# A change to a kernel

A Trainium2 kernel in raw Bass. Each change is traced through the code before it is run; then its result is given, and at the end why.

## The inputs

From the reference program:

~~~python
kernel_name = 'mk_gnn_resnorm_d2_gnn_r8_6c83c0'
~~~

The reference program's inputs, by name, type and shape:

~~~text
x: float32 [1250, 768]
src: int32 [20000]
dst: int32 [20000]
edge_type_3: int32 [20000]
L0_gnn_W: float32 [768, 768]
L0_gnn_b: float32 [768]
L1_gnn_W1: float32 [3, 768, 768]
L1_gnn_q1: float32 [768, 4]
L1_gnn_k1: float32 [768, 4]
L1_gnn_b1: float32 [768]
L1_gnn_W2: float32 [3, 768, 768]
L1_gnn_q2: float32 [768, 1]
L1_gnn_k2: float32 [768, 1]
L1_gnn_b2: float32 [768]
~~~

## The kernel

This version passes the check below. Parts that the changes do not touch are left out, as marked.

~~~python
from contextlib import ExitStack
import concourse.bass as bass
from concourse import mybir
F32 = mybir.dt.float32
F32R = mybir.dt.float32r
BF16 = mybir.dt.bfloat16
F16 = mybir.dt.float16
I32 = mybir.dt.int32
U16 = mybir.dt.uint16
ALU = mybir.AluOpType
ACT = mybir.ActivationFunctionType
AX = mybir.AxisListType
# ... lines 13 to 16 left out
D = 768
# ... lines 18 to 20 left out
P = 125
NT = N // P
CH = 128
FC = D // CH
FW = D // 2
# ... lines 26 to 63 left out
def ring_of_rows(high, low, width):
    halves = [a[:].rearrange("p c n -> p (c n)")[:, 0:QR // 2 * 4 * width].bitcast(F32).rearrange("p (s d) -> p s d", d=width)
              for a in (high, low)]
    def quad(q):
        return halves[q % QR // 2][:, q % 2 * 4:q % 2 * 4 + 4]
    return quad
def front(kit, keep, lists, x, src_t, dst_t, ety_t, dst, w0, b0, w1, q1, k1, wqk1, d_w1, w2, q2, k2, wqk2, d_gap, d_dl, d_x1, xH, xL):
    nc, sem = kit.nc, kit.sem
    ident = keep["ident"]
    edge_row, slot_dst, rel_hot, empty, pair_tile = lists
    with ExitStack() as ctx:
        def sb(name, shape, dt):
            return ctx.enter_context(nc.sbuf_tensor(f"fr_{name}", shape, dt))
        def S(name):
            return sem(f"fr_{name}")
        HC = WCOLS // 2
        V = 2 * H1
        WT = P // WIN
        CG = 2 * P
        UNITS = R * FC
# ... lines 84 to 89 stand in the diff
        idf = sb("idf", [P, 3, ET], F32)
        quot = sb("quot", [P, 3, ET], F32)
        row_key, col_key = sb("row_key", [P, ET], F32), sb("col_key", [P, ET], F32)
        keys = sb("keys", [P, 5 * ET], F32)
        key, local, pos, hi, lo = (keys[:, i * ET:(i + 1) * ET] for i in range(5))
        bias = keys[:, 0:D]
        tile = quot[:, 2]
        span = sb("span", [NG, 2], F32)
        spans = sb("spans", [NW, 2, NG], F32)
        step_no = sb("step_no", [NW, 2, NG], F32)
        win_span = sb("win_span", [NW, 2], F32)
        inside = sb("inside", [NW, NG], F32)
        dump = sb("dump", [NW, NG], F32)
        bounds = sb("bounds", [NW, 4], F32)
        brow = sb("brow", [1, NW, 4], F32)
        table = sb("table", [1, NW, 2], I32)
        io_col = sb("io_col", [P, WCOLS], F16)
        win_off = sb("win_off", [P, NW], F32)
        zeros = sb("zeros", [P, CH], BF16)
        identb = sb("identb", [P, P], BF16)
        big = sb("big", [P, 1], F32)
        io_f, io = sb("io_f", [CH, NCH], F32), sb("io", [CH, NCH], F16)
        tri, ones = sb("tri", [P, P], F32), sb("ones", [P, P], F32)
        total, pairs, ends, base, one10 = (sb(n, [P, NT], F32) for n in ("total", "pairs", "ends", "base", "one10"))
# ... lines 114 to 137 left out
        h0 = sb("h0", [P, NT, D], F32)
        starts = h0[:].rearrange("p t d -> p (t d)")[:, 0:NT * ET // 2].bitcast(BF16).rearrange("p (t c) -> p t c", c=ET)
        deg_hot = h0[:].rearrange("p t d -> p (t d)")[:, NT * ET // 2:NT * ET // 2 + DB * P].bitcast(BF16)\
            .rearrange("p (a c n) -> p a c n", a=2, n=P)
        T0 = NT * ET // 2 + DB * P
        tile_hot = h0[:].rearrange("p t d -> p (t d)")[:, T0:T0 + NT * ET // 2].bitcast(BF16).rearrange("p (c t) -> p c t", t=NT)
        passed = row_hot[0:1].rearrange("p k s n -> p (k s n)")[:, 0:NPAIR * (NT - 1)].rearrange("p (n t) -> p n t", t=NT - 1)
        degT = sb("degT", [NT, P], F32)
        deg, dinv = sb("deg", [P, NT], F32), sb("dinv", [P, NT], F32)
        raw = sb("raw", [CH, RG, D], F32)
# ... lines 148 to 158 left out
        ps = ctx.enter_context(nc.psum_tensor("fr_ps", [CH, 8, 512], F32))
        d_w0 = kit.dram("fr_d_w0", (D, D), F32)
        d_span = kit.dram("fr_d_span", (2, NG), F32)
        d_bounds = kit.dram("fr_d_bounds", (NW, 4), F32)
        ids_in, dst_in, iotas, chain, span_made, span_out, span_in, bounds_made, bounds_out, bounds_in, table_ready = (
            S("ids_in"), S("dst_in"), S("iotas"), S("chain"), S("span_made"), S("span_out"), S("span_in"), S("bounds_made"),
            S("bounds_out"), S("bounds_in"), S("table_ready"))
        lo_iota, tri_zero, tri_made, ones_made, starts_set = (
            S("lo_iota"), S("tri_zero"), S("tri_made"), S("ones_made"), S("starts_set"))
        raw_in = [S(f"raw_in{i}") for i in range(RG)]
        w0_copied = S("w0_copied")
        w0_in, qk1_in, qk2_in, bias_in, w2_in = S("w0_in"), S("qk1_in"), S("qk2_in"), S("bias_in"), S("w2_in")
        res_in = [S(f"res_in{i}") for i in range(2)]
        made, ident_ready, identb_ready, gap_filled = S("made"), S("ident"), S("identb"), S("gap_filled")
        x_turned, x_copied = S("x_turned"), S("x_copied")
        tile_hot_made, deg_hot_made, deg_used, deg_done, degT_copied, degT_turned, deg_made, root_deg, dinv_made = (
            S("tile_hot"), S("deg_hot"), S("deg_used"), S("deg_done"), S("degT_copied"), S("degT_turned"), S("deg_made"),
            S("root_deg"), S("dinv_made"))
        total_made, sums_done, base_made, lo_made, hi_made, list_used, list_done = (
            S("total_made"), S("sums_done"), S("base_made"), S("lo_made"), S("hi_made"), S("list_used"), S("list_done"))
# ... lines 179 to 185 stand in the diff
        step_free, hot_ready, window_done, window_copied = S("step_free"), S("hot_ready"), S("window_done"), S("window_copied")
        gap_turned, gaps_made = S("gap_turned"), S("gaps_made")
        gap_out = [S(f"gap_out{i}") for i in range(GR)]
        a_made, agg_done, taken, var_ready, root_done, normed, turned, turned_copied, xh_made, xl_made = (
            S("a_made"), S("agg_done"), S("taken"), S("var_ready"), S("root_done"), S("normed"), S("turned"), S("turned_copied"),
            S("xh_made"), S("xl_made"))
        out_done = [S(f"out_done{i}") for i in range(VR)]
        block = ctx.enter_context(nc.Block())
        WHY = "the table is clamped to these bounds where it is made"
        def x_rows(i):
            return i * CH, min(CH, N - i * CH)
        def w2_window(w):
            n, k = w // WT, w % WT
            return 2 * (n - 1) + k // 3 if k in (1, 4) and 1 <= n <= UNITS // 2 else None
        def window_range(w, engine):
            _, (first, end) = nc.values_load_multi_w_load_instructions(
                table[0:1, w:w + 1], engines=[engine], min_val=0, max_val=NG,
                skip_runtime_bounds_check_because=WHY)
            first = nc.s_assert_within(first, 0, NG - 1, skip_runtime_bounds_check_because=WHY)
            end = nc.s_assert_within(end, 1, NG, skip_runtime_bounds_check_because=WHY)
            return first, end
        @block.sync
        def _(sp):
            def load(e):
                o = e - RG
                if NT > o >= 0:
                    sp.wait_ge(x_turned, o + 1)
                elif o >= NT:
                    sp.wait_ge(w_turned, o - NT + 1)
                    sp.wait_ge(s_low, o - NT + 1)
                s = e % RG
                if e < NT:
                    n0, nn = x_rows(e)
                    sp.dma_start(raw[0:nn, s], x[n0:n0 + nn, :]).then_inc(raw_in[s], 16)
                else:
                    r, c = (e - NT) // FC, (e - NT) % FC
                    sp.dma_start(raw[:, s], w1[r, c * CH:(c + 1) * CH, :]).then_inc(raw_in[s], 16)
# ... lines 223 to 235 left out
                for p0, pn in PARTS:
                    sp.dma_start(res[p0:p0 + pn, n % 2], x[n * P + p0:n * P + p0 + pn, :]).then_inc(res_in[n % 2], 16)
            def x1_out(n):
                sp.wait_ge(normed, n + 1)
                for p0, pn in PARTS:
                    sp.dma_start(d_x1[n * P + p0:n * P + p0 + pn, :], v_sb[p0:p0 + pn, n % VR]).then_inc(out_done[n % VR], 16)
            for i, a in enumerate((src_t, dst_t, ety_t)):
                sp.dma_start(ids[:, i, :], a).then_inc(ids_in, 16)
            for e in range(RG):
                load(e)
            sp.dma_start(step_dst, dst.rearrange("(p n) -> p n", p=NG)).then_inc(dst_in, 16)
            for e in range(RG, NT):
                load(e)
            sp.dma_start(d_w0, w0).then_inc(w0_copied, 16)
            sp.wait_ge(w0_copied, 16)
            for h in range(2):
                sp.dma_start(w0s[:, 3 * h:3 * h + 3], d_w0[h * 3 * CH:(h + 1) * 3 * CH, :].rearrange("(c p) f -> p c f", p=CH))\
                  .then_inc(w0_in, 16)
            sp.wait_ge(span_made, 2)
            for m in range(2):
                sp.dma_start(d_span[m].rearrange("(p o) -> p o", o=1), span[:, m:m + 1]).then_inc(span_out, 16)
# ... lines 257 to 266 stand in the diff
            sp.dma_start(brow[:], d_bounds.rearrange("(o w) f -> o w f", o=1)).then_inc(bounds_in, 16)
            for u in range(UNITS):
                split_out(u)
                if u + RG < UNITS:
                    load(NT + u + RG)
            sp.wait_ge(w_turned, UNITS)
            for n in range(2):
                residual(n)
            load_w2(0)
            sp.wait_ge(h0_done, 2 * NT)
            for i, a in enumerate((q2, k2)):
                sp.dma_start(qk2[:, i, :], a.rearrange("n o -> o n").to_broadcast([CH, D])).then_inc(qk2_in, 16)
            sp.wait_ge(list_used, ET // LB)
            sp.dma_start(bias, b0.rearrange("(o n) -> o n", o=1).to_broadcast([P, D])).then_inc(bias_in, 16)
            sp.wait_ge(dst_copied, 1)
            sp.dma_start(d_dl.rearrange("(a c n) -> c a n", a=2, n=CH), dT[:]).then_inc(dst_out, 16)
            for n in range(NT):
                for r in range(R):
                    q = n * R + r
                    sp.wait_ge(gaps_made, q + 1)
                    sp.dma_start(d_gap[n, r], gap_rows[:, q % GR]).then_inc(gap_out[q % GR], 16)
# ... lines 288 to 303 left out
        def _(pool):
            def iota(out, pattern, base, mult):
                return pool.iota(out, pattern, base=base, channel_multiplier=mult, allow_small_or_imprecise_dtypes=True)
            pool.memset(ident[:], 0.0).then_inc(made, 1)
            pool.wait_ge(made, 1)
            pool.affine_select(out=ident[:], in_=ident[:], compare_op=ALU.not_equal, fill=1.0, base=0,
                               pattern=[[-1, CH]], channel_multiplier=1).then_inc(ident_ready, 1)
            iota(io_f[:], [[1, NCH]], 0, 0).then_inc(lo_iota, 1)
            iota(io_colf, [[1, WCOLS]], 0, 0).then_inc(iotas, 1)
            iota(step_no[:, 0, :], [[1, NG]], 1, 0).then_inc(iotas, 1)
            iota(step_no[:, 1, :], [[-1, NG]], NG, 0).then_inc(iotas, 1)
            iota(win_span[:], [[WIN - 1, 2]], 0, WIN).then_inc(iotas, 1)
            iota(win_off[:], [[WCOLS, NW]], 0, 0).then_inc(iotas, 1)
            pool.memset(zeros[:], 0.0).then_inc(iotas, 1)
            pool.memset(big[:], -NO_EDGE).then_inc(iotas, 1)
            pool.memset(starts, 1.0).then_inc(starts_set, 1)
            pool.wait_ge(starts_set, 1)
            pool.memset(starts[:, :, 0:1], 0.0).then_inc(starts_set, 1)
            pool.memset(tri[:], 0.0).then_inc(tri_zero, 1)
            pool.wait_ge(tri_zero, 1)
            pool.affine_select(out=tri[:], in_=tri[:], compare_op=ALU.is_ge, fill=1.0, base=0, pattern=[[-1, P]],
# ... lines 325 to 330 stand in the diff
            pool.wait_ge(h0_done, 2 * NT)
            for n in range(NT):
                pool.wait_ge(xh_made, n + 1)
                pool.tensor_tensor(xL[:, :, n * P:(n + 1) * P], x1f[:, n % 2], xH[:, :, n * P:(n + 1) * P].bitcast(F32), ALU.subtract)\
                    .then_inc(xl_made, 1)
        @block.vector
        def _(v):
            n_links = [0]
            def link(ins):
                n_links[0] += 1
                ins.then_inc(chain, 1)
                v.wait_ge(chain, n_links[0])
            def rounded(out, in_, scale, shift):
                link(v.tensor_scalar(out, in_, scale, shift, ALU.mult, ALU.add))
                link(v.tensor_scalar(out, out, INTEGERS, None, ALU.add))
                link(v.tensor_scalar(out, out, -INTEGERS, None, ALU.add))
            def deg_hots(b):
                if b >= 2:
                    v.wait_ge(deg_used, b - 1)
                i_p = io[0:P, 0:P].rearrange("p (o n) -> p o n", o=1).to_broadcast([P, DB, P])
                k = local[:, b * DB:(b + 1) * DB].rearrange("p (t o) -> p t o", o=1).to_broadcast([P, DB, P])
                v.tensor_tensor(deg_hot[:, b % 2], i_p, k, ALU.is_equal).then_inc(deg_hot_made, 1)
            def list_hots(b):
# ... lines 354 to 358 left out
                for c in range(b * LB, (b + 1) * LB):
                    for a, val in enumerate((idf[:, 0], key)):
                        v.tensor_scalar(hi_val[:, c % (LR * LB), a], io[0:P], hi[:, c:c + 1], val[:, c:c + 1], ALU.is_equal, ALU.mult)\
                         .then_inc(hi_made, 1)
            def split_low(u):
# ... lines 364 to 367 left out
                v.tensor_tensor(sL[:, u % 2], raw[:, e % RG], sH[:, u % 2].bitcast(F32), ALU.subtract).then_inc(s_low, 1)
            def sum_w2(u):
# ... lines 370 to 373 left out
                for a in range(2):
                    if 2 * u + a:
                        v.wait_ge(w2_summed, 2 * u + a)
                    v.tensor_tensor_reduce(prod, w2_raw, qk2[:, a], 1.0, 0.0, ALU.mult, ALU.add,
                                           wqk2[:, c, a, 0, r:r + 1]).then_inc(w2_summed, 1)
            def set_bounds():
# ... lines 380 to 382 left out
                link(v.scalar_tensor_tensor(out=inside[:], in0=spans[:, 1, :], scalar=win_span[:, 0:1], in1=dump[:],
                                            op0=ALU.is_ge, op1=ALU.mult))
                link(v.tensor_tensor_reduce(dump[:], inside[:], step_no[:, 1, :], 1.0, 0.0, ALU.mult, ALU.max, bounds[:, 2:3]))
                link(v.tensor_tensor_reduce(dump[:], inside[:], step_no[:, 0, :], 1.0, 1.0, ALU.mult, ALU.max, bounds[:, 1:2]))
                link(v.tensor_scalar(bounds[:, 0:1], bounds[:, 2:3], -1.0, float(NG), ALU.mult, ALU.add))
# ... lines 388 to 400 left out
            for i, (k, d) in enumerate(((0, P), (1, WIN), (1, P))):
                link(v.tensor_scalar(quot[:, i], idf[:, k], 1.0 / d, 0.5 / d - 0.5, ALU.mult, ALU.add))
            link(v.tensor_scalar(quot[:], quot[:], INTEGERS, None, ALU.add))
            link(v.tensor_scalar(quot[:], quot[:], -INTEGERS, None, ALU.add))
            link(v.scalar_tensor_tensor(out=local, in0=tile, scalar=-float(P), in1=idf[:, 1], op0=ALU.mult, op1=ALU.add))
# ... lines 406 to 409 left out
            v.wait_ge(starts_set, 2)
            link(v.tensor_tensor_scan(run_f, starts.rearrange("p t c -> p (t c)"), in_tile_f, 0.0, ALU.mult, ALU.add))
            v.tensor_copy(total[:], run[:, :, ET - 1]).then_inc(total_made, 1)
            for b in range(ET // DB):
                deg_hots(b)
                if b == 1:
                    v.wait_ge(dst_in, 16)
                    link(v.tensor_copy(step_dstf, step_dst))
                    v.tensor_reduce(span[:, 0:1], step_dstf, AX.X, ALU.min).then_inc(span_made, 1)
                    v.tensor_reduce(span[:, 1:2], step_dstf, AX.X, ALU.max).then_inc(span_made, 1)
            link(v.scalar_tensor_tensor(out=key, in0=idf[:, 2], scalar=float(CH), in1=local, op0=ALU.mult, op1=ALU.add))
            link(v.tensor_scalar(key, key, 1.0, None, ALU.add))
            v.scalar_tensor_tensor(out=row_key[:], in0=quot[:, 0], scalar=-float(P), in1=idf[:, 0],
                                   op0=ALU.mult, op1=ALU.add)
            link(v.scalar_tensor_tensor(out=col_key[:], in0=quot[:, 1], scalar=float(WCOLS - WIN), in1=idf[:, 1],
                                        op0=ALU.mult, op1=ALU.add))
            link(v.scalar_tensor_tensor(out=quot[:, 0], in0=idf[:, 2], scalar=float(NT), in1=quot[:, 0],
                                        op0=ALU.mult, op1=ALU.add))
            link(v.scalar_tensor_tensor(out=col_key[:], in0=quot[:, 0], scalar=float(WIN), in1=col_key[:],
                                        op0=ALU.mult, op1=ALU.add))
# ... lines 430 to 440 stand in the diff
            v.wait_ge(root_deg, 1)
            v.reciprocal(dinv[:], deg[:]).then_inc(dinv_made, 1)
            link(v.tensor_tensor(run, run, in_tile, ALU.mult))
            link(v.tensor_reduce(pos, run.rearrange("p t c -> p c t"), AX.X, ALU.add))
            link(v.tensor_scalar(pos, pos, -1.0, None, ALU.add))
            rounded(hi, pos, 1.0 / CH, 0.5 / CH - 0.5)
            link(v.scalar_tensor_tensor(out=lo, in0=hi, scalar=-float(CH), in1=pos, op0=ALU.mult, op1=ALU.add))
            for b in range(ET // LB):
                list_hots(b)
                if 1 <= b <= UNITS:
                    split_low(b - 1)
                if b == 2:
                    set_bounds()
                if b == 10:
                    set_table()
            link(v.tensor_tensor(passed, io_f[0:1, 0:NPAIR].rearrange("o (p t) -> o p t", t=1).to_broadcast([1, NPAIR, NT - 1]),
                                 ends[0:1, 0:NT - 1].rearrange("o (p t) -> o p t", p=1).to_broadcast([1, NPAIR, NT - 1]), ALU.is_ge))
            link(v.tensor_reduce(pair_f[:], passed, AX.X, ALU.add))
            link(v.tensor_copy(pair_tile[:], pair_f[:]))
            steps = v.alloc_register("steps_made")
# ... lines 461 to 476 left out
            def take(n):
# ... lines 478 to 483 left out
                for hf in range(2):
                    cols = slice(hf * FW, (hf + 1) * FW)
                    v.scalar_tensor_tensor(out=v_sb[:, n % VR, cols], in0=ps[0:P, 6 + hf, 0:FW], scalar=dinv[:, n:n + 1],
                                           in1=bias[:, cols], op0=ALU.mult, op1=ALU.add).then_inc(taken, 1)
# ... lines 488 to 498 left out
            def variance(n):
# ... lines 500 to 503 left out
                for hf in range(2):
                    link(v.bn_stats(stats[:, n % 2, hf], v_sb[:, n % VR, hf * FW:(hf + 1) * FW]))
                link(v.bn_aggr(mv[:, n % 2], stats[:, n % 2].rearrange("p a b -> p (a b)")))
                v.tensor_scalar(rstd[:, n % 2], mv[:, n % 2, 1:2], LN_EPS, None, ALU.add).then_inc(var_ready, 1)
            def norm(n):
# ... lines 509 to 511 left out
                v.tensor_scalar(vt, vt, mv[:, n % 2, 0:1], rstd[:, n % 2], ALU.subtract, ALU.mult).then_inc(normed, 1)
            def unpack():
# ... lines 514 to 518 left out
                rounded(s_rel, s_key, 1.0 / CH, 0.5 / CH - 0.5)
                v.scalar_tensor_tensor(out=slot_dst[:], in0=s_rel, scalar=-float(CH), in1=s_key, op0=ALU.mult, op1=ALU.add)\
                 .then_inc(dst_made, 1)
            def unpack_rows():
                v.wait_ge(dst_made, 1)
                link(v.scalar_tensor_tensor(out=s_row, in0=s_rel, scalar=float(N), in1=s_src, op0=ALU.mult, op1=ALU.add))
                v.tensor_copy(edge_row[:], s_row).then_inc(unpacked, 1)
                v.tensor_scalar(empty[:], slot_dst[:], 0.0, NO_EDGE, ALU.is_equal, ALU.mult).then_inc(unpacked, 1)
# ... lines 527 to 543 left out
                    if k == 1 and n >= 2:
                        take(n - 2)
                    if k == 2 and n >= 2:
                        variance(n - 2)
                    if k == 3 and n >= 2:
                        norm(n - 2)
                    if w2_window(w) is not None:
                        sum_w2(w2_window(w))
        @block.scalar
        def _(act):
            def split_high(u):
                e = NT + u
                act.wait_ge(raw_in[e % RG], 16 * (e // RG + 1))
                if u >= 2:
                    act.wait_ge(s_out[u % 2], 32 * (u // 2))
                act.activation(sH[:, u % 2], raw[:, e % RG], ACT.Copy).then_inc(s_high, 1)
            def copy_wT(u):
                act.wait_ge(w_turned, u + 1)
                if u >= 2:
                    act.wait_ge(w_product, u - 1)
                b = 2 * (u % 2)
# ... lines 565 to 576 stand in the diff
                if k == 0 and g >= 2:
                    act.wait_ge(a_made, 2 * (g - 1))
                    act.wait_ge(gap_turned, 2 * R * (g - 1))
                for h in range(2):
                    us = slice(h * U // 2, (h + 1) * U // 2)
                    act.activation(C[:, g % 2, us, k * WIN:(k + 1) * WIN],
                                   ps[:, 2 * (w % 2) + h, 0:HC].rearrange("p (u d) -> p u d", d=WIN),
                                   ACT.Copy).then_inc(window_copied, 1)
            def make_gap(n, r):
                q = n * R + r
                act.wait_ge(gap_turned, q + 1)
                if q == 0:
                    act.wait_ge(gap_filled, 1)
                    act.wait_ge(iotas, 7)
                if q >= GR:
                    act.wait_ge(gap_out[q % GR], 16 * (q // GR))
                act.activation(gap_rows[0:P, q % GR].rearrange("p (a b n) -> p a b n", a=2, n=P),
                               ps[0:P, 4:6].bitcast(BF16)[:, :, 0:5 * (P + 1)]
                               .rearrange("p a (b n) -> p a b n", n=P + 1)[:, :, :, 0:P].bitcast(U16),
                               ACT.Relu, bias=big[:], scale=NO_EDGE).then_inc(gaps_made, 1)
            def copy_x1(n):
                act.wait_ge(turned, n + 1)
                if n >= 2:
                    act.wait_ge(xl_made, n - 1)
                else:
                    act.wait_ge(s_out[n], 32 * UNITS // 2)
                act.activation(x1f[:, n % 2].rearrange("p (a c) n -> p a c n", a=2),
                               ps[:, 4:6, 0:3 * P].rearrange("p a (c n) -> p a c n", n=P), ACT.Copy).then_inc(turned_copied, 1)
                act.wait_ge(turned_copied, n + 1)
                act.activation(xH[:, :, n * P:(n + 1) * P], x1f[:, n % 2], ACT.Copy).then_inc(xh_made, 1)
            act.wait_ge(ident_ready, 1)
            act.activation(identb[:], ident[0:P, 0:P], ACT.Copy).then_inc(identb_ready, 1)
            for i in range(NT):
                n0, nn = x_rows(i)
                b = 2 * (i % 2)
                act.wait_ge(x_turned, i + 1)
# ... lines 613 to 628 stand in the diff
            act.activation(wqk1[:].rearrange("p c a h r -> p r c (a h)"),
                           ps[:, 7, 0:UNITS * V].rearrange("p (r c v) -> p r c v", r=R, c=FC), ACT.Copy).then_inc(wqk1_copied, 1)
            for n in range(NT + 2):
                for k in range(WT):
                    if n < NT:
                        copy_window(n * WT + k)
                    if n * WT + k == 1:
                        act.wait_ge(dst_turned, 1)
                        act.activation(dT[:], ps[0:NPAIR, 4, 0:2 * CH].rearrange("p (a n) -> p a n", a=2), ACT.Copy)\
                           .then_inc(dst_copied, 1)
                    if 1 <= n <= NT and k < R:
                        make_gap(n - 1, k)
                    if k == 2 and n >= 2:
                        act.wait_ge(var_ready, n - 1)
                        act.activation(rstd[:, n % 2], rstd[:, n % 2], ACT.Sqrt).then_inc(root_done, 1)
                    if k == 4 and n >= 2:
                        copy_x1(n - 2)
        @block.tensor
        def _(pe):
            def turn_x(i):
                n0, nn = x_rows(i)
                b = 2 * (i % 2)
                pe.wait_ge(raw_in[i % RG], 16 * (i // RG + 1))
                if i >= 2:
                    pe.wait_ge(x_copied, i - 1)
                for c in range(FC):
                    tr = pe.transpose(ps[:, b + c // 3, (c % 3) * CH:(c % 3) * CH + nn],
# ... lines 656 to 662 stand in the diff
                    mm = pe.matmul(ps[0:P, 4 + k % 2, 0:FW], xT[:, c, j * P:(j + 1) * P], w0s[:, c, hf * FW:(hf + 1) * FW],
                                   start=(c == 0), stop=(c == FC - 1))
                mm.then_inc(h0_done, 1)
            def turn_w(u):
                e = NT + u
                b = 2 * (u % 2)
                pe.wait_ge(raw_in[e % RG], 16 * (e // RG + 1))
                if u >= 2:
                    pe.wait_ge(wt_copied, u - 1)
                for c in range(FC):
                    tr = pe.transpose(ps[:, b + c // 3, (c % 3) * CH:(c % 3 + 1) * CH],
                                      raw[:, e % RG, c * CH:(c + 1) * CH], ident[:])
                tr.then_inc(w_turned, 1)
            def product(u):
                pe.wait_ge(wt_copied, u + 1)
                if u == 0:
                    pe.wait_ge(qk1_in, 32)
                    pe.wait_ge(deg_made, 1)
                for c in range(FC):
                    mm = pe.matmul(ps[:, 7, u * V:(u + 1) * V], wT[:, u % 2, c * CH:(c + 1) * CH],
# ... lines 683 to 690 left out
            def list_part(b):
                pe.wait_ge(lo_made, b + 1)
                for c in range(b * LB, (b + 1) * LB):
                    pe.wait_ge(hi_made, 2 * (c + 1))
                    mm = pe.matmul(ps[:, 6, 0:2 * NCH], lo_hot[:, b % LR, c % LB],
                                   hi_val[:, c % (LR * LB)].rearrange("p a n -> p (a n)"), start=(c == 0), stop=(c == ET - 1))
                mm.then_inc(list_used, 1)
# ... lines 698 to 723 left out
            def turn_dst():
                pe.wait_ge(h0_made, 2 * NT)
                pe.wait_ge(dst_made, 1)
                for a in range(2):
                    tr = pe.transpose(ps[0:NPAIR, 4, a * CH:(a + 1) * CH], slot_dst[:, a * NPAIR:(a + 1) * NPAIR], ident[:])
                tr.then_inc(dst_turned, 1)
            def turn_counts(n, r):
                q = n * R + r
                if r == 0:
                    pe.wait_ge(window_copied, 2 * WT * (n + 1))
                    if n >= 2:
                        pe.wait_ge(turned_copied, n - 1)
                if q == 0:
                    pe.wait_ge(dst_copied, 1)
                if q:
                    pe.wait_ge(gaps_made, q)
                po = ps[0:P, 4:6].bitcast(BF16)
                for j in range(NT):
                    tr = pe.transpose(po[:, j // 5, (j % 5) * (P + 1):(j % 5) * (P + 1) + P],
                                      C[0:P, (n // 2) % 2, r * NT + j, (n % 2) * P:(n % 2 + 1) * P].bitcast(BF16), identb[:])
                tr.then_inc(gap_turned, 1)
            def aggregate(n, j0, j1):
                if j0 == 0:
                    pe.wait_ge(a_made, n + 1)
# ... lines 748 to 754 stand in the diff
                    for hf in range(2):
                        mm = pe.matmul(ps[0:P, 6 + hf, 0:FW], A[:, n % 2, j], h0[:, j, hf * FW:(hf + 1) * FW],
                                       start=(j == 0), stop=(j == NT - 1))
                if j1 == NT:
                    mm.then_inc(agg_done, 1)
            def turn_x1(n):
                pe.wait_ge(normed, n + 1)
                pe.wait_ge(gaps_made, min(n + 2, NT) * R)
                if n == NT - 1:
                    pe.wait_ge(turned_copied, n)
                for c in range(FC):
                    tr = pe.transpose(ps[:, 4 + c // 3, (c % 3) * P:(c % 3 + 1) * P], v_sb[:, n % VR, c * CH:(c + 1) * CH],
                                      ident[0:P, 0:P])
                tr.then_inc(turned, 1)
            pe.wait_ge(ident_ready, 1)
            for i in range(RG):
                turn_x(i)
# ... lines 772 to 801 stand in the diff
            product(UNITS - 1)
            pe.wait_ge(list_used, ET // LB)
            pe.sem_inc(list_done, 1)
            pe.wait_ge(table_ready, 1)
            pe.wait_ge(identb_ready, 1)
            pe.wait_ge(iotas, 7)
            pe.sem_inc(step_free, KR)
            JS = [0, 0, 3, 6, 8, NT]
            for n in range(NT + 2):
                for k in range(WT):
                    if n < NT:
                        window(n * WT + k)
                    if n * WT + k == 1:
                        turn_dst()
                    if 1 <= n <= NT and k < R:
                        turn_counts(n - 1, k)
                    if k == 4 and n >= 2:
                        turn_x1(n - 2)
                    if 1 <= n <= NT and k:
                        aggregate(n - 1, JS[k], JS[k + 1])
def relation_layer(kit, keep, lists, masks, masks_r, name, H, xH, xL, w, wqk, bias, d_gap, d_dl, bias_first, residual, out):
# ... lines 823 to 826 left out
    with ExitStack() as ctx:
        def sb(name_, shape, dt):
            return ctx.enter_context(nc.sbuf_tensor(f"{name}_{name_}", shape, dt))
        def S(name_):
            return sem(f"{name}_{name_}")
        HH = max(H // 2, 1)
        W = FW // HH
        SW = FW + 2 * HH
# ... lines 835 to 840 left out
        SW1 = FW + H1
# ... lines 842 to 844 left out
        WW = FW if first else FW + 2
# ... lines 846 to 848 left out
        wraw = None if first else sb("wraw", [CH, WR, FW], F32)
# ... lines 850 to 866 left out
            before = sb("before", [CH, VE * D], F32)
# ... lines 868 to 899 left out
        ps = ctx.enter_context(nc.psum_tensor(f"{name}_ps", [CH, 8, 512], F32))
# ... lines 901 to 924 left out
        blocks = [(r, hf) for r in range(R) for hf in range(2)]
# ... lines 926 to 944 left out
        def _(sp):
            def weights(b, c):
                r, hf = blocks[b]
                rows_, cols = slice(c * CH, (c + 1) * CH), slice(hf * FW, (hf + 1) * FW)
# ... lines 949 to 971 left out
            def store(k):
                b, j = units[k]
                r, hf = blocks[b]
                sp.wait_ge(xs_made, 2 * (k + 1))
                n0 = r * N + j * P
                for p0, pn in PARTS:
                    sp.dma_start(d_xr[n0 + p0:n0 + p0 + pn, hf * SW:(hf + 1) * SW], xs[p0:p0 + pn, k % XR]).then_inc(xs_out[k % XR], 16)
# ... lines 979 to 1007 left out
            for k, (b, j) in enumerate(units):
# ... lines 1009 to 1054 left out
        def _(pool):
            pool.iota(io_1[:], [[1, P]], base=1, channel_multiplier=0, allow_small_or_imprecise_dtypes=True).then_inc(iotas, 1)
            pool.iota(io_p[:], [[0, 1]], base=1, channel_multiplier=1, allow_small_or_imprecise_dtypes=True).then_inc(iotas, 1)
# ... lines 1058 to 1069 left out
        def _(act):
            def weight_high(b, c):
# ... lines 1072 to 1075 left out
                if c == 0:
                    if b == 0:
                        act.wait_ge(kw_high, 1)
                    act.activation(wH[:, b % 2, :, FW:WW], kwH[:].rearrange("p c (a h r) -> p c a h r", a=2, r=R)[:, :, :, 0, blocks[b][0]]
                                   .bitcast(F32), ACT.Copy)
                act.activation(wH[:, b % 2, c, 0:FW], wraw[:, k % WR], ACT.Copy).then_inc(wh_made, 1)
            def rows_out(k):
                b, j = units[k]
                r, hf = blocks[b]
# ... lines 1085 to 1090 left out
                act.activation(s[:, :, 0:W], ps[0:P, k % 4, 0:FW].rearrange("p (x d) -> p x d", d=W), ACT.Copy).then_inc(xs_made, 1)
                if not first:
                    act.activation(s[:, :, W + 1:W + 2], ps[0:P, k % 4, FW + 1:FW + 2].rearrange("p (x d) -> p x d", d=1), ACT.Copy)\
                       .then_inc(xs_made, 1)
                if k == KQ_AT:
                    act.wait_ge(kq_done, 1)
                    act.activation(kq[:].rearrange("p t a h r -> p (t a h r)"), ps[0:P, 7, 0:NT * 2 * HR], ACT.Copy)\
                       .then_inc(kq_copied, 1)
                    act.wait_ge(kq_copied, 1)
                if first:
                    act.activation(s[:, :, W + 1], kq[:, j, 1, hf * HH:hf * HH + HH, r], ACT.Copy).then_inc(xs_made, 1)
            def key_copies():
                for b, (n0, gn) in enumerate(GROUPS):
                    act.wait_ge(kqT_done, b + 1)
                    act.activation(kqT[:, n0:n0 + gn], ps[0:2 * HR, 4 + b, 0:gn], ACT.Copy).then_inc(kqT_copied, 1)
            def low_exp(t):
# ... lines 1107 to 1109 left out
                act.activation(low_sb[:, t % 2], h_sb[:, t % 3], ACT.Relu, scale=-1.0).then_inc(low_made, 1)
                act.wait_ge(low_made, t + 1)
                act.activation(low_sb[:, t % 2], low_sb[:, t % 2], ACT.Exp, scale=-1.0).then_inc(elu_exp, 1)
            def h_high(u):
                b = 4 + 2 * (u % 2)
                act.wait_ge(turned, u + 1)
                act.activation(xH[:, :, u * P:(u + 1) * P].rearrange("p (a c) n -> p a c n", a=2),
                               ps[:, b:b + 2, 0:3 * P].rearrange("p a (c n) -> p a c n", n=P), ACT.Copy).then_inc(hh_made, 1)
            act.activation(kwH[:], wqk[:].rearrange("p c a h r -> p c (a h r)"), ACT.Copy).then_inc(kw_high, 1)
# ... lines 1119 to 1134 left out
            for k, (b, j) in enumerate(units):
# ... lines 1136 to 1140 left out
                if k == (NU - 5 if first else PICK_AT):
                    act.wait_ge(rqf_made, 2)
                    act.activation(rq[:, :, :, 0], rqf[:].rearrange("p t a h r -> p t (a h) r"), ACT.Copy).then_inc(rq_high, 1)
            for q in range(NQ):
                act.wait_ge(alpha_made, q + 1)
                act.activation(ex[:, 4 * q:4 * q + 4], al[:, q % 2, 0], ACT.Exp).then_inc(exped, 1)
                if first:
# ... lines 1148 to 1151 left out
                    for c in range(4):
                        for h in range(HD, H):
                            ins = act.activation(hot[:, q % 2, c, h], plain[:, q % 2, c], ACT.Copy, scale=ex[:, 4 * q + c, h:h + 1])
                    ins.then_inc(hot_made_act, 1)
            if not first:
                for t in range(NT + 1):
# ... lines 1158 to 1160 left out
                    if t:
                        u = t - 1
                        act.wait_ge(shift_made, u + 1)
                        act.activation(v_tile(u), v_tile(u), ACT.Identity, bias=shift[:, u % 2], scale=rstd[:, u % 2])\
                           .then_inc(normed, 1)
        @block.vector
        def _(v):
# ... lines 1168 to 1172 left out
            def weight_low(b, c):
                k = b * FC + c
                v.wait_ge(wh_made, k + 1)
                if c == 0:
                    v.tensor_copy(wL[:, b % 2, :, FW:WW], kwL[:].rearrange("p c (a h r) -> p c a h r", a=2, r=R)[:, :, :, 0, blocks[b][0]]
                                  .bitcast(F32))
                v.tensor_tensor(wL[:, b % 2, c, 0:FW], wraw[:, k % WR], wH[:, b % 2, c, 0:FW].bitcast(F32), ALU.subtract).then_inc(wl_made, 1)
# ... lines 1180 to 1190 left out
            def make_rows():
# ... lines 1192 to 1195 left out
                link(v.scalar_tensor_tensor(out=sm[:, 1], in0=sm[:, 0], scalar=SLOPE, in1=sm[:, 0], op0=ALU.mult, op1=ALU.max))
# ... lines 1197 to 1199 left out
                v.scalar_tensor_tensor(out=rqf[:, :, 1], in0=q, scalar=SLOPE, in1=m3, op0=ALU.mult, op1=ALU.subtract)\
# ... lines 1201 to 1213 left out
            def take_picked(g):
                cs = slice(g * PIECE, (g + 1) * PIECE)
                v.wait_ge(picked_done, g + 1)
                v.tensor_tensor(picked[:], ps[:, 6 + g % 2, 0:PIECE * XH * 2 * R].rearrange("p (c x r) -> p c x r", x=XH, r=2 * R),
                                rel_hot[:, cs].rearrange("p c (o a) r -> p c o (a r)", o=1).to_broadcast([CH, PIECE, XH, 2 * R]),
                                ALU.mult).then_inc(picked_taken, 1)
# ... lines 1220 to 1223 left out
            def alpha(q):
# ... lines 1225 to 1230 left out
                v.scalar_tensor_tensor(out=al[:, q % 2, 1], in0=k, scalar=SLOPE, in1=rqe[:, cs, H:XH], op0=ALU.mult, op1=ALU.add)\
# ... lines 1232 to 1242 left out
            def weighted_hot(q):
# ... lines 1244 to 1246 left out
                if first:
                    v.wait_ge(plain_made, q + 1)
                    v.tensor_tensor(hot[:, q % 2, :, 0:HD],
                                    plain[:, q % 2].rearrange("p c (o n) -> p c o n", o=1).to_broadcast([CH, 4, HD, P]),
                                    ex[:, 4 * q:4 * q + 4, 0:HD].rearrange("p c (h o) -> p c h o", o=1).to_broadcast([CH, 4, HD, P]),
                                    ALU.mult)\
                     .then_inc(hot_made, 1)
                else:
                    for c in range(4):
                        ins = v.tensor_scalar(hot[:, q % 2, c, 0], io_1[:], slot_dst[:, 4 * q + c:4 * q + c + 1],
                                              ex[:, 4 * q + c, 0:1], ALU.is_equal, ALU.mult)
# ... lines 1258 to 1271 left out
            def take(t):
                vt = v_tile(t).rearrange("p (a d) -> p a d", a=2)
                v.scalar_tensor_tensor(out=vt, in0=acc_seg[:, t, :, 0:W], scalar=zr[:, t, 0:1], in1=vt, op0=ALU.mult, op1=ALU.add)\
                 .then_inc(taken, 1)
            def take_first(t):
                if t >= 3:
                    v.wait_ge(turned, t - 2)
                for h in range(H1):
                    hs = slice(h * FH, (h + 1) * FH)
                    ins = v.scalar_tensor_tensor(out=h_sb[:, t % 3, hs], in0=acc_first[:, t, h, 0:FH], scalar=zr_first[:, t, h:h + 1],
                                                 in1=brow_first[:, hs], op0=ALU.mult, op1=ALU.add)
# ... lines 1283 to 1294 left out
            def variance(t):
                v.wait_ge(taken, NT + t + 1)
                v.bn_stats(stats[:, t % 2, 0], v_tile(t)[:, 0:FW])
                link(v.bn_stats(stats[:, t % 2, 1], v_tile(t)[:, FW:D]))
# ... lines 1299 to 1302 left out
            def scale_and_shift(t):
                v.wait_ge(root_done, t + 1)
                link(v.reciprocal(rstd[:, t % 2], rstd[:, t % 2]))
                v.scalar_tensor_tensor(out=shift[:, t % 2], in0=mv[:, t % 2, 0:1], scalar=-1.0, in1=rstd[:, t % 2], op0=ALU.mult,
                                       op1=ALU.mult).then_inc(shift_made, 1)
# ... lines 1308 to 1314 left out
            else:
# ... lines 1316 to 1332 left out
                for k, (b, j) in enumerate(units):
# ... lines 1334 to 1396 left out
        def _(pe):
            def products(b):
# ... lines 1399 to 1403 left out
                for c in range(FC):
                    for q, (a, y) in enumerate(((kwH, xH), (kwH, xL), (kwL, xH))):
# ... lines 1406 to 1408 left out
            def transform(k):
                b, j = units[k]
                if j == 0:
                    if first:
                        pe.wait_ge(w_in[b % 2], 32 * FC * (b // 2 + 1))
                    else:
                        pe.wait_ge(wl_made, (b + 1) * FC)
                if k >= 4:
                    pe.wait_ge(xs_made, 2 * (k - 4) + (1 if first else 2))
                if not first and k < NT:
                    pe.wait_ge(hl_made, k + 1)
                for c in range(FC):
                    for q, (a, y) in enumerate(((xH, wH), (xL, wH), (xH, wL))):
                        mm = pe.matmul(ps[0:P, k % 4, 0:WW], a[:, c, j * P:(j + 1) * P], y[:, b % 2, c],
                                       start=(c == 0 and q == 0), stop=(c == FC - 1 and q == 2))
                mm.then_inc(xr_done, 1)
# ... lines 1425 to 1470 left out
            if not first:
                for t in range(NT + 2):
                    if t < NT:
                        turn(t)
                    if t >= 2:
                        transform(t - 2)
            for b in range(3):
                products(b)
            for k in range(0 if first else NT, NU):
                transform(k)
# ... lines 1481 to 1540 left out
~~~

## The check

Each version is built for the chip and then run in the instruction-level simulator with its race detector on. The run must end, and the outputs must be finite and agree with the reference within bounds. A version can fail by a data race, a semaphore race, a deadlock, NaN or inf, wrong values, a read of memory that it has not written, or a refusal by the build. The simulator fills memory that was never written with NaN and refuses most reads of bytes that still belong to an earlier tile. The race detector takes semaphore waits and drains, with what follows from them, as order. Queue order serves between TensorE's matmuls and transposes, except in the row-tile case below; on another engine it does not order a compute instruction's write after an earlier compute instruction's read, whatever the distance. It also counts as data races, when nothing orders them, two engines on one PSUM bank and 32-partition quadrant, reads included; two matmuls from different row tiles of one tiling mode into one bank and quadrant; and two Pool instructions in which different Q7 cores both read or both write the same 16 partitions, the cores being counted from each operand's start partition. A wait on an engine's compute instruction covers its earlier compute instructions. Most reads of SBUF or PSUM bytes last written under another tensor's name are refused, padding included.

## Change 1, to the kernel above

~~~diff
--- before.py
+++ after.py
@@ -84,6 +84,8 @@
         DB, LB = 16, 8
         LR = 2
         RG = 6
+        TILES = list(range(5, NT)) + list(range(5))
+        AHEAD = 5
         KR = 4
         GR = 2
         VR = 3
@@ -179,7 +181,7 @@
         unpacked = S("unpacked")
         dst_made, rows_made, dst_turned, dst_copied, dst_out = (
             S("dst_made"), S("rows_made"), S("dst_turned"), S("dst_copied"), S("dst_out"))
-        h0_done, h0_made = S("h0_done"), S("h0_made")
+        h0_done, h0_made, h0_scaled = S("h0_done"), S("h0_made"), S("h0_scaled")
         w_turned, wt_copied, w_product, wqk1_copied, s_high, s_low, w2_summed = (
             S("w_turned"), S("wt_copied"), S("w_product"), S("wqk1_copied"), S("s_high"), S("s_low"), S("w2_summed"))
         s_out = [S(f"s_out{i}") for i in range(2)]
@@ -257,10 +259,10 @@
             for i, a in enumerate((q1, k1)):
                 sp.dma_start(qk1[:, :, i, :], a.rearrange("(c p) h -> p c h", p=CH),
                              allow_slow_non_contiguous=True).then_inc(qk1_in, 16)
+            for u in range(RG):
+                load(NT + u)
             sp.wait_ge(span_out, 32)
             sp.dma_start(spans[:], d_span.rearrange("(o m) t -> o m t", o=1).to_broadcast([NW, 2, NG])).then_inc(span_in, 16)
-            for u in range(RG):
-                load(NT + u)
             sp.wait_ge(bounds_made, 1)
             sp.dma_start(d_bounds, bounds[:]).then_inc(bounds_out, 16)
             sp.wait_ge(bounds_out, 16)
@@ -325,6 +327,11 @@
                                channel_multiplier=1).then_inc(tri_made, 1)
             pool.memset(ones[:], 1.0).then_inc(ones_made, 1)
             pool.memset(one10[:], 1.0).then_inc(ones_made, 1)
+            pool.wait_ge(dinv_made, 1)
+            for i, j in enumerate(TILES):
+                pool.wait_ge(h0_made, 2 * (i + 1))
+                pool.tensor_scalar(h0[:, j], h0[:, j], dinv[:, j:j + 1], None, ALU.mult).then_inc(h0_scaled, 1)
+            pool.wait_ge(h0_scaled, NT)
             pool.wait_ge(list_done, 1)
             pool.wait_ge(iotas, 7)
             pool.memset(gap_rows[96:CH], -NO_EDGE).then_inc(gap_filled, 1)
@@ -430,11 +437,11 @@
             v.wait_ge(degT_turned, 1)
             v.tensor_scalar(deg[:], ps[0:P, 7, 400:400 + NT], 1.0, None, ALU.add).then_inc(deg_made, 1)
             v.wait_ge(sums_done, 1)
-            rounded(pairs[:], ps[0:P, 5, NT:2 * NT], 0.5 / CH, 0.5 - 0.25 / CH)
+            rounded(pairs[:], ps[0:P, 6, 372:372 + NT], 0.5 / CH, 0.5 - 0.25 / CH)
             v.wait_ge(ones_made, 2)
             link(v.tensor_tensor_scan(ends[:], one10[:], pairs[:], 0.0, ALU.mult, ALU.add))
             link(v.tensor_tensor(base[:], ends[:], pairs[:], ALU.subtract))
-            v.scalar_tensor_tensor(out=base[:], in0=base[:], scalar=2.0 * CH, in1=ps[0:P, 5, 0:NT], op0=ALU.mult, op1=ALU.add)\
+            v.scalar_tensor_tensor(out=base[:], in0=base[:], scalar=2.0 * CH, in1=ps[0:P, 6, 360:360 + NT], op0=ALU.mult, op1=ALU.add)\
              .then_inc(base_made, 1)
             v.wait_ge(base_made, 1)
             link(v.tensor_tensor(run, run, base[:].rearrange("p (t o) -> p t o", o=1).to_broadcast([P, NT, ET]), ALU.add))
@@ -565,12 +572,9 @@
                 act.activation(wT[:, u % 2].rearrange("p (a n) -> p a n", a=2), ps[:, b:b + 2, 0:FW], ACT.Copy)\
                    .then_inc(wt_copied, 1)
             def copy_h0(k):
-                j, hf = k // 2, k % 2
+                j, hf = TILES[k // 2], k % 2
                 act.wait_ge(h0_done, k + 1)
-                if k == 0:
-                    act.wait_ge(sums_done, 1)
-                act.activation(h0[:, j, hf * FW:(hf + 1) * FW], ps[0:P, 4 + k % 2, 0:FW], ACT.Copy,
-                               scale=dinv[:, j:j + 1]).then_inc(h0_made, 1)
+                act.activation(h0[:, j, hf * FW:(hf + 1) * FW], ps[0:P, 4 + k % 2, 0:FW], ACT.Copy).then_inc(h0_made, 1)
             def copy_window(w):
                 g, k = w // (2 * WT), w % (2 * WT)
                 act.wait_ge(window_done, w + 1)
@@ -613,16 +617,19 @@
                 act.activation(xT[:, :, n0:n0 + nn].rearrange("p (a c) n -> p a c n", a=2),
                                ps[:, b:b + 2, 0:3 * CH].rearrange("p a (c n) -> p a c n", n=CH)[:, :, :, 0:nn],
                                ACT.Copy).then_inc(x_copied, 1)
+            copy_h0(0)
             act.wait_ge(deg_done, 1)
             act.activation(degT[:], ps[0:NT, 7, 256:256 + P], ACT.Copy).then_inc(degT_copied, 1)
             act.wait_ge(deg_made, 1)
             act.activation(deg[:], deg[:], ACT.Sqrt).then_inc(root_deg, 1)
-            act.wait_ge(dinv_made, 1)
-            for j in range(NT):
-                for hf in range(2):
-                    copy_h0(2 * j + hf)
-                if j < NT - 1:
-                    for u in (2 * j, 2 * j + 1):
+            for k in range(1, AHEAD):
+                copy_h0(k)
+            for i in range(NT):
+                for k in (AHEAD + 2 * i, AHEAD + 2 * i + 1):
+                    if k < 2 * NT:
+                        copy_h0(k)
+                if i < NT - 1:
+                    for u in (2 * i, 2 * i + 1):
                         split_high(u)
                         copy_wT(u)
             act.wait_ge(w_product, UNITS)
@@ -656,7 +663,7 @@
                                       raw[0:nn, i % RG, c * CH:(c + 1) * CH], ident[0:nn, 0:nn])
                 tr.then_inc(x_turned, 1)
             def transform(k):
-                j, hf = k // 2, k % 2
+                j, hf = TILES[k // 2], k % 2
                 if k >= 2:
                     pe.wait_ge(h0_made, k - 1)
                 for c in range(FC):
@@ -748,7 +755,7 @@
                     if n:
                         pe.wait_ge(taken, 2 * n)
                     else:
-                        pe.wait_ge(h0_made, 2 * NT)
+                        pe.wait_ge(h0_scaled, NT)
                         pe.wait_ge(wqk1_copied, 1)
                         pe.wait_ge(rows_made, 1)
                 for j in range(j0, j1):
@@ -772,30 +779,32 @@
             pe.wait_ge(total_made, 1)
             pe.wait_ge(tri_made, 1)
             pe.wait_ge(ones_made, 2)
-            pe.matmul(ps[0:P, 5, 0:NT], tri[:], total[:], start=True, stop=True)
-            pe.matmul(ps[0:P, 5, NT:2 * NT], ones[:], total[:], start=True, stop=True).then_inc(sums_done, 1)
+            pe.matmul(ps[0:P, 6, 360:360 + NT], tri[:], total[:], start=True, stop=True)
+            pe.matmul(ps[0:P, 6, 372:372 + NT], ones[:], total[:], start=True, stop=True).then_inc(sums_done, 1)
             pe.wait_ge(tile_hot_made, 1)
             for b in range(ET // DB):
                 degrees(b)
-                if b % 2 and RG + b // 2 < NT:
-                    turn_x(RG + b // 2)
+                for i in (RG + 2 * b, RG + 2 * b + 1):
+                    if i < NT:
+                        turn_x(i)
+                if b == 6:
+                    pe.wait_ge(x_copied, NT)
+                    pe.wait_ge(w0_in, 32)
+                    transform(0)
             pe.wait_ge(deg_used, ET // DB)
             pe.sem_inc(deg_done, 1)
             pe.wait_ge(degT_copied, 1)
             pe.transpose(ps[0:P, 7, 400:400 + NT], degT[:], ident[0:NT, 0:NT]).then_inc(degT_turned, 1)
-            pe.wait_ge(x_copied, NT)
-            pe.wait_ge(w0_in, 32)
-            transform(0)
+            for k in range(1, AHEAD):
+                transform(k)
             pe.wait_ge(base_made, 1)
-            transform(1)
-            for j in range(NT):
-                if j:
-                    transform(2 * j)
-                    transform(2 * j + 1)
-                for b in (2 * j, 2 * j + 1):
-                    list_part(b)
-                if j < NT - 1:
-                    for u in (2 * j, 2 * j + 1):
+            for i in range(NT):
+                for m in range(2):
+                    list_part(2 * i + m)
+                    if AHEAD + 2 * i + m < 2 * NT:
+                        transform(AHEAD + 2 * i + m)
+                if i < NT - 1:
+                    for u in (2 * i, 2 * i + 1):
                         turn_w(u)
                         if u:
                             product(u - 1)
~~~

### Trace

1. Hunks in order.
- Constants: `TILES` = 5..9 then 0..4 and `AHEAD = 5`.
- One new semaphore, `h0_scaled`.
- sync: six `load(NT + u)` calls move ahead of the `span_out` wait.
- Pool: a loop scales `h0[:, j]` by `dinv` in place.
- Vector: the sums are read from bank 6, columns 360.. and 372.., no longer from bank 5.
- `copy_h0`: tile order changes; the scale and the `sums_done` wait go.
- ScalarE: `copy_h0(0)` comes before `deg_done`, the `dinv_made` wait goes, and copies run five ahead.
- `transform`: tile order changes.
- `aggregate`: waits on `h0_scaled`.
- TensorE: sums go to bank 6; `turn_x` calls come earlier in the degree loop, `transform(0)` moves into it, `transform(1..4)` before `base_made`, and the rest between list parts.

2. Sizes. `list_part` ran for 2·NT values and `list_used` is awaited at `ET // LB`. `j // 5` addresses two banks and the final `JS` entries 8, NT fit NT = 10. So ET = 160 and ET // DB = 10. The loop `i < NT - 1` gives 18 units, with FC = 6.

3. Does an early `h0` write hit the scratch views in `h0`? In float words, `starts` is 0..800, `deg_hot` 800..2800 (DB·P = 2000), `tile_hot` 2800..3600. Tile j starts at 768j, so tile 5 starts at 3840, above all three. `copy_h0(0)` writes 3840..4224 while degrees still run, clear of them. Tile 0 is first written at k = 10. By then ScalarE has passed `act.wait_ge(deg_done, 1)`, after all `degrees`, and `act.wait_ge(deg_made, 1)`, which Vector raises after the scan that reads `starts`. The printed views are all retired. Lines 148 to 158 are left out and could name others; nothing printed does.

4. Bank 6 for the sums. Columns 360..370 and 372..382 lie inside 512. The second `start=True` clears only bits, and nothing accumulates onto the first result; the Trainium skill's PSUM page states that `first_mm` clears bits, not data. Vector reads after `sums_done`. The next bank 6 writer is `list_part(0)`, after `pe.wait_ge(base_made, 1)`, which follows both Vector reads. Between them TensorE writes banks 0..3 (`turn_x`), 4 and 5 (`transform`) and 7 (degrees, transpose). Even if `2 * NCH` passed 360, the sums would already be consumed.

5. Banks 4 and 5. `transform(0)` writes bank 4 and `transform(1)` bank 5, with no earlier user now that the sums have left. `transform(2)` waits `h0_made` 1, `transform(3)` waits 2, `transform(19)` waits 18: each time the copy of k-2 is complete. `turn_dst` reuses bank 4 after `h0_made` 20. The open degree accumulation is in bank 7, so a `start` in bank 4 leaves its bits alone.

6. Degree loop. b = 0 turns tiles 6, 7 and b = 1 turns 8, 9, so `x_turned` reaches 10. Tile 6 needs `raw_in[0]` at 32; its load waits `x_turned` 1, given by the first six. At b = 6 `x_copied` 10 needs only ScalarE's copies, which precede `copy_h0(0)`. `w0_in` 32 is issued by sync before its `span_made` wait and depends on loads waiting `x_turned` up to 4. Vector's `deg_hots` depends on `deg_used` and `dst_in` alone. Could ScalarE hold TensorE up by waiting in `copy_h0(0)` first? It waits for `transform(0)`, which is issued before `deg_done`, so it is released.

7. Moved loads. `load(10..15)` has o = 4..9 and waits `x_turned` 5..10, all reached at b = 1 without the spans. Slots 4, 5, 0, 1, 2, 3 are overwritten only after their transposes. `raw_in` counts therefore rise only after the earlier waits on them. `span_in` is needed first in `set_bounds`, at list block 2, so the later issue closes no cycle.

8. Before lists. TensorE transposes `degT`, then runs `transform(1..4)`. `transform(3)` needs `copy_h0(1)`, which ScalarE reaches after `deg_made`; Vector gets there from `degT_turned`, already issued. Vector then waits `sums_done`, raised before. So `base_made` proceeds; `root_deg` is raised before `copy_h0(1)`, so `dinv` proceeds too.

9. List phase, i = 0: `list_part(0)`, `transform(5)`, `list_part(1)`, `transform(6)`, `turn_w(0)`, `turn_w(1)`, `product(0)`. ScalarE does copies 5, 6, then `split_high(0)`. Vector's `split_low(0)` needs that split and comes after `list_hots(1)`, so `list_part(1)` is not blocked. `split_high(1)` follows `copy_wT(0)`, fed by `turn_w(0)`; `list_hots(3)` follows `split_low(1)`.
Middle, i = 3: `transform(11)` and `transform(12)` wait `h0_made` 10 and 11; ScalarE has copied 0..10 by the end of its i = 2, and copy 11 follows.
i = 7: k = 19 runs and 20 is skipped on both engines. Totals are 20 each, and i = 8, 9 have lists only. No cycle in the printed waits.

10. Pool scaling. `pool.wait_ge(h0_made, 2 * (i + 1))` covers k = 2i and 2i+1, exactly the two halves of `TILES[i]`. `dinv_made` orders the scalar read. Operands are SBUF fp32 starting at partition 0, so no PSUM access and no core mismatch among the ten. `gap_rows[96:CH]` starts elsewhere, but `pool.wait_ge(h0_scaled, NT)` separates it from them. Pool's earlier products (`ones_made`, `tri_made`) precede the loop, and `gap_filled` is needed only in `make_gap`, so nothing the loop awaits depends on Pool's later work.

11. Values and readers. A plain copy followed by one fp32 multiply equals the former scaled copy to rounding. `transform` and `copy_h0` use the same `j`, so rows match. `aggregate(0)` waits `h0_scaled` 10, all tiles. Only Pool increments `h0_scaled`, only ScalarE `h0_made`. SBUF does not grow; one semaphore is added, whose total cannot be formed here.

12. Weighing: the riskiest access is the early copy into `h0` while its scratch views live; it is closed by 3840 > 3600 and by the `deg_done` and `deg_made` waits before tile 0. Remaining doubt rests on unprinted aliases. The forecast is a pass.

Verdict before the run: it passes the check (chance of passing: 85 in 100).

### Result

The version passed the check. It also gave the right result on a Trainium2 chip.

## Why change 1 passed

A near version failed with a data race:

~~~text
RaceCondition: Serialization hazard (Pool instruction with Q7 core 6 writing SBUF partitions 96-111 then Pool instruction with Q7 core 0 writing SBUF partitions 96-111): the earlier instruction is Pool instruction #31 and engine Pool is only synchronized with Pool instructions through #21 when the current instruction issues; two Q7 cores both reading, or both writing, the same 16 SBUF partitions at the same time can corrupt data and hang the Pool engine (seen on trn2 hardware). Make the Pool engine wait for the earlier instruction's completion before it issues the current one.
Earlier instruction:
[cut]
~~~

From that version to this one:

~~~diff
--- before.py
+++ after.py
@@ -332,4 +332,5 @@
                 pool.wait_ge(h0_made, 2 * (i + 1))
                 pool.tensor_scalar(h0[:, j], h0[:, j], dinv[:, j:j + 1], None, ALU.mult).then_inc(h0_scaled, 1)
+            pool.wait_ge(h0_scaled, NT)
             pool.wait_ge(list_done, 1)
             pool.wait_ge(iotas, 7)
~~~

The easiest place to break was Pool's new neighbour pair. The loop's `pool.tensor_scalar(h0[:, j], h0[:, j], dinv[:, j:j + 1], None, ALU.mult)` writes partitions 0 to 124, counted from 0, so core 6 writes partitions 96-111. The next Pool write, `pool.memset(gap_rows[96:CH], -NO_EDGE)`, counts its cores from 96, so core 0 writes 96-111. `pool.wait_ge(h0_scaled, NT)` makes all ten scalings complete before the memset issues.

The near version lacks only that line. Its message names core 6 and then core 0 writing 96-111, with Pool synchronized through #21 while the earlier instruction is #31. The pair is likely the last scaling and the `gap_rows` memset. The remaining waits, `list_done` and `iotas`, are raised by work that does not follow the scaling.

The deciding rule, that two cores must not both write the same 16 partitions without a completion wait, comes from the message and the check. The Trainium skill's GPSIMD page agrees that consecutive Pool instructions are no barrier between cores.

The other risk closes too: the early `copy_h0(0)` writes `h0` from float word 3840, past the scratch end at 3600, and tile 0 is first copied at k = 10, after `deg_done` and `deg_made`.

The trace in hindsight. The forecast was right. Step 10 decided it: it set `gap_rows[96:CH]` against the start-0 scalings and quoted the separating wait, though without working out that cores 6 and 0 meet on 96-111. Step 12 ranked the `h0` scratch overlap as riskiest instead; the near run shows a failure at the Pool wait.

Step 9 is false in "`i = 8, 9` have lists only": with `if i < NT - 1`, i = 8 still runs `turn_w(16)`, `turn_w(17)`, `product(15)` and `product(16)`; only i = 9 has lists alone. The outcome is untouched.

Step 3 left a doubt about unprinted aliases in `h0`, and step 11 one about the semaphore total. The passing run settles both for the check, and the chip result was right.

To carry over. When a change adds Pool instructions before one whose operand starts at another partition, count the Q7 cores from each operand's start and look for a wait on the earlier instructions' completion semaphore between them.
